# A change to a kernel

A Trainium2 kernel in raw Bass. Each change is traced through the code before it is run; then its result is given, and at the end why.

## The inputs

From the reference program:

~~~python
kernel_name = 'mk_xattn_ffn_d4_seqx_r4_ba49c8'
~~~

The reference program's inputs, by name, type and shape:

~~~text
x: float32 [2, 1024, 256]
ctx_1024: float32 [2, 77, 256]
L0_xattn_Wq: float32 [256, 1024]
L0_xattn_Wkv: float32 [256, 2048]
L0_xattn_Wo: float32 [1024, 256]
L0_xattn_ln1_w: float32 [256]
L0_xattn_ln1_b: float32 [256]
L0_xattn_ln2_w: float32 [256]
L0_xattn_ln2_b: float32 [256]
L0_ffn_Wg: float32 [256, 8]
L0_ffn_bg: float32 [8]
L0_ffn_W1: float32 [8, 256, 256]
L0_ffn_b1: float32 [8, 256]
L0_ffn_W2: float32 [8, 256, 256]
L0_ffn_b2: float32 [8, 256]
L1_xattn_Wq: float32 [256, 256]
L1_xattn_bq: float32 [256]
L1_xattn_Wkv: float32 [512, 256]
L1_xattn_bkv: float32 [512]
L1_xattn_Wo: float32 [256, 256]
L1_xattn_bo: float32 [256]
L1_ffn_router_w: float32 [8, 256]
L1_ffn_router_b: float32 [8]
L1_ffn_temperature: float32 [1]
L1_ffn_wg: float32 [8, 256, 512]
L1_ffn_wp: float32 [8, 256, 512]
L1_ffn_wo: float32 [8, 512, 256]
L2_xattn_wq: float32 [256, 256]
L2_xattn_bq: float32 [256]
L2_xattn_wk: float32 [256, 256]
L2_xattn_bk: float32 [256]
L2_xattn_wv: float32 [256, 256]
L2_xattn_bv: float32 [256]
L2_xattn_wo: float32 [256, 256]
L2_xattn_bo: float32 [256]
L2_ffn_ln1_w: float32 [256]
L2_ffn_ln2_w: float32 [256]
L2_ffn_wq: float32 [256, 256]
L2_ffn_wk: float32 [256, 256]
L2_ffn_wv: float32 [256, 256]
L2_ffn_wo: float32 [256, 256]
L2_ffn_gate_w: float32 [8, 256]
L2_ffn_w1: float32 [8, 512, 256]
L2_ffn_w2: float32 [8, 256, 512]
L2_ffn_w3: float32 [8, 512, 256]
L3_ffn_phi: float32 [256, 64, 32]
L3_ffn_W: float32 [64, 256, 256]
L3_ffn_b: float32 [64, 256]
~~~

## The kernel

This version passes the check below. Parts that the changes do not touch are left out, as marked.

~~~python
from contextlib import ExitStack
import concourse.bass as bass
from concourse import mybir
ALU = mybir.AluOpType
ACT = mybir.ActivationFunctionType
F32 = mybir.dt.float32
F32R = mybir.dt.float32r
U32 = mybir.dt.uint32
AX = mybir.AxisListType
P = 128
B = 2
S = 1024
T = B * S
D = 256
C = D // P
CTX = 77
BLK = 512
NBLK = T // BLK
TILES = T // P
EPS = 1e-5
# ... lines 21 to 35 stand in the diff
        self.semaphores = []
        stack.callback(self.clear)
    def clear(self):
        for s in self.semaphores:
            self.nc.gpsimd.sem_clear(s)
    def sb(self, name, shape, dt=F32):
        return self.stack.enter_context(self.nc.sbuf_tensor(f"{self.stage}_{name}", shape, dt))
    def psum(self, name="banks"):
        return self.stack.enter_context(self.nc.psum_tensor(f"{self.stage}_{name}", [P, 8, BLK], F32))
    def sem(self, name):
        self.semaphores.append(self.stack.enter_context(self.nc.semaphore(f"{self.stage}_{name}")))
        return self.semaphores[-1]
def load_stage(nc, stage, pairs):
    with ExitStack() as stack:
        loaded = Scope(nc, stack, stage).sem("loaded")
        with nc.Block() as block:
            @block.sync
            def _(sp):
                for dst, src in pairs:
                    sp.dma_start(dst, src).then_inc(loaded, 16)
# ... lines 56 to 61 stand in the diff
        squared = sc.sb("squared", [P, GROUP, C, BLK])
        logvar = sc.sb("logvar", [P, GROUP, BLK])
        rstd = sc.sb("rstd", [P, GROUP, BLK])
# ... lines 65 to 67 left out
        ps = sc.psum()
        mean_ready, centred_ready, squared_ready = sc.sem("mean_ready"), sc.sem("centred_ready"), sc.sem("squared_ready")
        var_ready, log_ready, rstd_ready = sc.sem("var_ready"), sc.sem("log_ready"), sc.sem("rstd_ready")
        log2_ready, rstd2_ready, scaled = sc.sem("log2_ready"), sc.sem("rstd2_ready"), sc.sem("scaled")
        normed, shifted = sc.sem("normed"), sc.sem("shifted")
# ... lines 73 to 76 left out
        with nc.Block() as block:
# ... lines 78 to 83 left out
            def _(pe):
                def mean(n):
# ... lines 86 to 92 left out
                for n in range(-AHEAD, len(jobs)):
# ... lines 94 to 97 left out
                    w = jobs[n][3]
                    pe.wait_ge(squared_ready, n + 1)
# ... lines 100 to 105 stand in the diff
                    dve.wait_ge(*small)
                for n in range(len(jobs)) if not rms else []:
                    src, dst, t0, w = jobs[n][:4]
                    dve.wait_ge(mean_ready, n + 1)
                    dve.tensor_tensor(centred(n), src[:, :, t0:t0 + w], ps[:, n, 0:w].unsqueeze(1).broadcast_to([P, C, w]),
                                      ALU.subtract).then_inc(centred_ready, 1)
                for n, (_, dst, t0, w, scale, _, also) in enumerate(jobs):
                    if also is not None:
                        dst2, scale2 = also
                        dve.wait_ge(rstd2_ready, n + 1)
                        for c in range(C):
                            dve.scalar_tensor_tensor(out=dst2[:, c, t0:t0 + w], in0=centred(n)[:, c], scalar=scale2[:, c:c + 1],
                                                     in1=rstd2[:, n, 0:w], op0=ALU.mult, op1=ALU.mult).then_inc(scaled, 1)
# ... lines 119 to 162 left out
def norm_jobs(src, dst, scale=None, shift=None, twice=False, also=None):
    return [(src, dst, n * BLK, BLK, scale, None if shift is None else (shift, twice), also) for n in range(NBLK)]
# ... lines 165 to 171 stand in the diff
    PIECE = KEYS // 3
    PW = PIECE + 1
    KT = S // P + 1
# ... lines 175 to 179 left out
    OTHER = [slice(DH, P), slice(0, DH)]
# ... lines 181 to 184 left out
    with ExitStack() as stack:
        sc = Scope(nc, stack, "A")
# ... lines 187 to 193 left out
        part_max = sc.sb("part_max", [P, UNITS, 3])
        nmax = sc.sb("nmax", [P, UNITS])
# ... lines 196 to 202 stand in the diff
            for j in range(2):
                pool.memset(k_two[AUX[j]:AUX[j] + 1, :, j, :].bitcast(F32), 1.0).then_inc(ones_set, 1)
# ... lines 205 to 214 left out
        ps = sc.psum()
# ... lines 216 to 218 left out
        s = {n: sc.sem(n) for n in names.split()}
# ... lines 220 to 223 left out
        def units(engine, body, prologue=None):
# ... lines 225 to 234 left out
        def _(sp):
            def load_in(pair):
                sp.dma_start(wqkv[:, :, :, :], w_qkv[pair].rearrange("o p t c n -> p (o t) c n")).then_inc(s["in_loaded"], 16)
            def load_out(pair):
                sp.dma_start(wo[:, :], w_o[pair].rearrange("o p n -> p (o n)")).then_inc(s["out_loaded"], 16)
            def send_rows(m, b):
                sp.wait_ge(s["rows_ready"], m + 1)
# ... lines 242 to 244 left out
            def pair_of_units(hp, pair, following):
# ... lines 246 to 251 left out
                send_rows(2 * hp + 1, 1)
                if following is not None:
# ... lines 254 to 266 stand in the diff
                for blk in range(2):
                    for c in range(C):
# ... lines 269 to 276 left out
            def project_k(m, b):
                if isinstance(m, int) and m < 2:
                    pe.wait_ge(s["q_lo"], 2 * m + 2)
                else:
                    pe.wait_ge(s["x_added"], 2 * m - 2)
# ... lines 282 to 309 left out
            def rows(m):
# ... lines 311 to 492 left out
                dve.tensor_copy(nmax_rows[:, :], ps[0:UNITS, 7, 0:P]).then_inc(s["rows_ready"], 1)
            def add(n, b, c):
                dve.wait_ge(s["y_ps"], 2 * n + c + 1)
                part = x[:, c, b * S:(b + 1) * S]
                dve.tensor_tensor(part, part, bank_pair(6), ALU.add).then_inc(s["x_added"], 1)
# ... lines 498 to 534 left out
def chain(engine, sem):
    count = [0]
    def step(instruction):
        count[0] += 1
        instruction.then_inc(sem, 1)
        engine.wait_ge(sem, count[0])
    return step
def top_experts(dve, step, order, score, left, index, keep, firsts, onehots, tops):
    wide = [P, TILES, E]
    for k, hot in enumerate(onehots):
# ... lines 545 to 550 left out
        if k + 1 < len(onehots):
            step(dve.tensor_scalar(keep[:, :, :], hot, -1.0, 1.0, ALU.mult, ALU.add))
            step(dve.tensor_tensor(index[:, :, :], score[:, :, :], keep[:, :, :], ALU.mult))
            step(dve.tensor_scalar(keep[:, :, :], hot, -3.0e38, None, ALU.mult))
            step(dve.tensor_tensor(left[:, :, :], index[:, :, :], keep[:, :, :], ALU.add))
def moe(nc, name, kind, func, hidden, pairs, consts, x, y, t, plus, norm):
# ... lines 557 to 565 stand in the diff
    RAWS = len(t["soft_raw_loaded"])
    w_rows = t[f"{name}_w"]
    ROW = w_rows.shape[1]
    W_IN, W_OUT = pairs * C * hidden, MC * D
    PIECE = 1024
    PIECES, IN_PIECES = (W_IN + W_OUT) // PIECE, -(-W_IN // PIECE)
    biased = ROW > W_IN + W_OUT
# ... lines 573 to 593 stand in the diff
            bias_t = sc.sb("router_b", [P, E])
            small.append((bias_t[:, :], t[f"{name}_router_b"]))
            bias = bias_t[:, :]
        if kind == "sinkhorn":
            temp_t = sc.sb("temperature", [P, 1])
            small.append((temp_t[:, :], t[f"{name}_temperature"]))
# ... lines 600 to 628 stand in the diff
        h_hi = sc.sb("h_hi", [P, 2, MC, SLOT], F32R)
        h_lo = sc.sb("h_lo", [P, 2, MC, SLOT], F32R)
# ... lines 631 to 684 stand in the diff
                pool.indirect_dma_start(out=raw[:, i % RAWS, :], out_offset=None, in_=w_rows,
                                        in_offset=bass.IndirectOffsetOnAxis(ap=row_of[:, i:i + 1], axis=0))\
                    .then_inc(raw_loaded[i % RAWS], 16)
            pool.memset(ones_n[:, :], 1.0).then_inc(s["ones_ready"], 1)
            if rounds:
                pool.wait_ge(s["maxima_ready"], 1)
                pool.partition_all_reduce(colv[:, 1, :], colv[:, 0, :], P, bass.bass_isa.ReduceOp.max).then_inc(s["maxima_all"], 1)
# ... lines 692 to 718 stand in the diff
        @block.tensor
        def _(pe):
            pe.wait_ge(small_loaded, 16 * len(small))
# ... lines 722 to 726 left out
            for n in range(TILES // 2):
# ... lines 728 to 732 left out
                if n >= 4:
                    pe.wait_ge(s["tok_ready"], n - 3)
                for k in range(2):
                    for c in range(C):
                        at = 2 * n + k
                        mm = pe.transpose(ps[:, 4 + n % 4, k * D + c * P:k * D + (c + 1) * P], y[:, c, at * P:(at + 1) * P],
                                          consts["ident"][:, :])
                mm.then_inc(s["tok_ps"], 1)
            for r in range(rounds):
                pe.wait_ge(s["sums_ready"], r + 1)
                pe.matmul(ps[:, 1, 0:G], consts["ones"][:, :], colv[:, 3, :], start=True, stop=True).then_inc(s["sums_all"], 1)
# ... lines 744 to 752 stand in the diff
                    for h in range(H):
                        mm = pe.transpose(ps[:, T_BANKS[i % 2], (c * H + h) * P:(c * H + h + 1) * P],
                                          tile_in[:, i % LOADS, h, c * P:(c + 1) * P], consts["ident"][:, :])
                mm.then_inc(s["turned_ps"], 1)
# ... lines 757 to 773 left out
            def out(i):
                pe.wait_ge(s["w_lo_ready"], PIECES * i + PIECES)
                pe.wait_ge(s["h_lo_ready"], QS * (i + 1))
                if i >= 2:
                    pe.wait_ge(s["z_ready"], i - 1)
                for h in range(H):
                    k = 0
                    for m in range(MC):
                        for part, w_part in ((h_hi, 0), (h_lo, 0), (h_hi, 1)):
                            mm = pe.matmul(ps[:, OUT_BANKS[i % 2], h * D:(h + 1) * D], part[:, i % 2, m, h * P:(h + 1) * P],
# ... lines 784 to 790 stand in the diff
                for q in range(QS):
# ... lines 792 to 794 left out
                if i + 2 < SLOTS:
# ... lines 796 to 810 stand in the diff
            step = chain(dve, s["dve_step"])
# ... lines 812 to 824 left out
            dve.wait_ge(small_loaded, 16 * len(small))
# ... lines 826 to 860 left out
            dve.sem_inc(s["hot_ready"], 1)
# ... lines 862 to 888 left out
            dve.tensor_scalar(row_of[:, :], row_f[:, :], part_c[:, 0:1], None, ALU.add).then_inc(s["rows_ready"], 1)
# ... lines 890 to 892 left out
            step(dve.scalar_tensor_tensor(out=base, in0=base, scalar=float(SLOT), in1=shift, op0=ALU.mult, op1=ALU.subtract))
            step(dve.tensor_tensor(place[:, :], cum[:, :], total, ALU.subtract))
            step(dve.tensor_tensor(place[:, :], place[:, :], before, ALU.add))
# ... lines 896 to 936 stand in the diff
            def w_lo(i, j):
                dve.wait_ge(s["w_hi_ready"], PIECES * i + j + 1)
                cells = slice(j * PIECE, (j + 1) * PIECE)
                dve.tensor_tensor(w_split[:, i % 2, 1, cells], raw[:, i % RAWS, cells], w_split[:, i % 2, 0, cells].bitcast(F32),
                                  ALU.subtract).then_inc(s["w_lo_ready"], 1)
            def multiply(i, q):
                n = QS * i + q
                dve.wait_ge(s["active_ready"], n + 1)
                bank = ps[:, 1 + pairs * (n % 2) + 1, :].rearrange("p (m n) -> p m n", m=QM)
                dve.tensor_tensor(active[:, n % 2], active[:, n % 2], bank, ALU.mult).then_inc(s["product_ready"], 1)
            def h_low(i, q):
                n = QS * i + q
                dve.wait_ge(s["h_hi_ready"], n + 1)
                cells = slice(QM * q, QM * q + QM)
                dve.tensor_tensor(h_lo[:, i % 2, cells], active[:, n % 2], h_hi[:, i % 2, cells].bitcast(F32),
                                  ALU.subtract).then_inc(s["h_lo_ready"], 1)
            def leave(i):
                dve.wait_ge(s["out_ps"], i + 1)
                if i >= ZS:
                    dve.wait_ge(z_stored[i % ZS], stored_before[i % ZS] + 16 * H * (i // ZS))
                bank = ps[:, (5, 6)[i % 2], :].rearrange("p (h d) -> p h d", h=H)
                if biased:
# ... lines 959 to 968 stand in the diff
                more = list(range(PIECES)) if i + 1 < SLOTS else []
# ... lines 970 to 978 left out
                for j in more[IN_PIECES:]:
# ... lines 980 to 995 stand in the diff
                act.wait_ge(s["act_asked"], n)
                act.activation(out, in_, f).then_inc(s["act_done"], 1)
            act.wait_ge(s["by_expert_ps"], 1)
            act.activation(logits_t[:, :], ps[:, 0, :], ACT.Copy).then_inc(s["by_expert_ready"], 1)
            for n in range(TILES // 2):
                act.wait_ge(s["tok_ps"], n + 1)
                act.activation(y_tok[:, 2 * n:2 * n + 2, 0:D], ps[:, 4 + n % 4, :].rearrange("p (k d) -> p k d", k=2),
                               ACT.Copy).then_inc(s["tok_ready"], 1)
# ... lines 1004 to 1007 left out
            def hi(i):
                act.wait_ge(s["turned_ps"], i + 1)
# ... lines 1010 to 1013 left out
            def w_hi(i, j):
# ... lines 1015 to 1018 left out
                cells = slice(j * PIECE, (j + 1) * PIECE)
                act.activation(w_split[:, i % 2, 0, cells], raw[:, i % RAWS, cells], ACT.Copy).then_inc(s["w_hi_ready"], 1)
            def activate(i, q):
# ... lines 1022 to 1025 left out
                bank = ps[:, 1 + pairs * (n % 2), :].rearrange("p (m n) -> p m n", m=QM)
                if biased:
                    for m in range(QM):
                        at = W_IN + W_OUT + QM * q + m
# ... lines 1030 to 1055 left out
def context_attention(nc, name, consts, x, y, ctx, t):
    DH = 16
# ... lines 1058 to 1066 left out
    with ExitStack() as stack:
        sc = Scope(nc, stack, name)
# ... lines 1069 to 1091 left out
        ps = sc.psum()
# ... lines 1093 to 1097 left out
        Q, ROWS = "q", "rows"
# ... lines 1099 to 1103 left out
        def rows_of(r):
            return slice(RG * r, RG * r + RG)
        def half_of(h):
# ... lines 1107 to 1280 left out
            def add(blk, c):
                dve.wait_ge(s["y_ps"], C * blk + c + 1)
                part = x[:, c, blk * BLK:(blk + 1) * BLK]
                dve.scalar_tensor_tensor(out=part, in0=ps[:, y_bank(blk, c), :], scalar=out_bias[:, c:c + 1], in1=part,
                                         op0=ALU.add, op1=ALU.add).then_inc(s["x_added"], 1)
# ... lines 1286 to 1316 left out
def self_attention(nc, consts, h, r, t):
    GROUPS, NH, DH = 4, 4, 16
    HR = P // 2
    KT = S // P
# ... lines 1321 to 1326 left out
    den, y_out, both, spread, value, piece, now, rows = "den", "y", "both", "spread", "value", "piece", "now", "rows"
# ... lines 1328 to 1367 left out
        sc = Scope(nc, stack, "F1")
# ... lines 1369 to 1383 left out
        raw = sc.sb("raw", [P, S])
# ... lines 1385 to 1388 left out
        ps = sc.psum()
# ... lines 1390 to 1393 left out
        def rows_of(hd):
            return slice(HR * (hd % 2), HR * (hd % 2) + HR)
# ... lines 1396 to 1653 left out
def align_stage(nc, consts, x, y, ctx, t):
    CK = 16
    W = S // CK
    SLOTS = CTX + CK - 1
    PAD = CK - 1
    ROWS = CTX + 2 * PAD
    LANES = 32 * B
# ... lines 1661 to 1670 left out
    with ExitStack() as whole:
# ... lines 1672 to 1679 left out
            norm = sc.sb("norm", [CTX, B])
# ... lines 1681 to 1756 left out
        with ExitStack() as stack:
            sc = Scope(nc, stack, "G2")
            move = sc.sb("move", [LANES, 2, SLOTS + 1, W + 1])
            left = sc.sb("left", [LANES, SLOTS + 1, W + 1])
# ... lines 1761 to 1800 left out
            def _(dve):
# ... lines 1802 to 1830 left out
                for i, n in enumerate(reversed(range(SLOTS))):
# ... lines 1832 to 1835 left out
                    cells = bass.AP(row.tensor, row.offset, [list(row.ap[0]), [1, 2], [1, W]])
# ... lines 1837 to 1847 left out
                    dve.tensor_tensor(part, part, ps[:, C * n:C * n + C, :], ALU.add).then_inc(s["x_added"], 1)
# ... lines 1849 to 1861 left out
def slots_stage(nc, consts, x, y, t, phi, phi_loaded, out):
    N, PS = 64, 32
    SL = N * PS
    Q = SL // BLK
    TB = S // P
    G = SL // P
    GE = P // PS
    assert G == TILES
    slots_dram = nc.dram_tensor("slots", [B, P, C, SL], F32).ap()
    with ExitStack() as outer:
        oc = Scope(nc, outer, "H")
        y_tok = oc.sb("y_tok", [P, TILES, D])
# ... lines 1874 to 1886 left out
        with ExitStack() as stack:
# ... lines 1888 to 1911 left out
            def _(pe):
# ... lines 1913 to 1919 left out
                                              y[:, c, tile * P:(tile + 1) * P], consts["ident"][:, :])
                    mm.then_inc(s["turned_ps"], 1)
                def gather(n):
                    q, m = steps[n]
                    pe.wait_ge(s["dispatch_ready"], B * n + B)
                    if n == 0:
                        pe.wait_ge(s["turned"], TURNS)
                    if m == 0 and q:
                        pe.wait_ge(s["staged_ready"], B * q)
                    for b in range(B):
                        for c in range(C):
                            mm = pe.matmul(ps[:, 4 + C * b + c, :], y_tok[:, b * TB + m, c * P:(c + 1) * P],
                                           dispatch[:, n % 2, b, :], start=m == 0, stop=m == TB - 1)
                    mm.then_inc(s["slots_ps"], 1)
# ... lines 1934 to 1961 left out
            def _(dve):
                def stage_out(q, b):
                    dve.wait_ge(s["slots_ps"], TB * (q + 1))
                    to = staged[:, b]
                    if q == Q - 1:
                        to = slots[b][:, :, q * BLK:(q + 1) * BLK]
# ... lines 1968 to 2001 left out
        with ExitStack() as stack:
# ... lines 2003 to 2016 left out
            def _(sp):
                def load(i):
                    if i >= RING:
                        sp.wait_ge(s["experts_ps"], i - RING + 1)
                        sp.wait_ge(s["made_ready"], B * (i - RING + 1))
                    if i:
                        sp.dma_start(w[i % RING][:, :, :, :], t["H_w"][order[i]]).then_inc(w_loaded[i % RING], 16)
                    sp.dma_start(bias[:, i % RING, :], t["H_b"][order[i]]).then_inc(bias_loaded[i % RING], 16)
                load(0)
                for q in range(Q - 1):
                    load(q + 1)
                    for b in range(B):
                        cells = (slice(None), slice(None), slice(q * BLK, (q + 1) * BLK))
# ... lines 2030 to 2092 left out
        with ExitStack() as stack:
            sc = Scope(nc, stack, "H3")
            RING = 4
            BT = BLK // P
            HALVES = S // BLK
# ... lines 2098 to 2111 left out
            def _(sp):
                for blk in range(NBLK):
                    sp.wait_ge(s["x_added"], blk + 1)
                    cells = (slice(None), slice(None), slice(blk * BLK, (blk + 1) * BLK))
# ... lines 2116 to 2130 left out
                def add(b):
                    dve.wait_ge(s["used"], HALVES * G * (b + 1))
                    for half in range(HALVES):
                        blk = b * HALVES + half
                        part = x[:, :, blk * BLK:(blk + 1) * BLK]
                        dve.tensor_tensor(part, part, ps[:, C * blk:C * blk + C, :], ALU.add).then_inc(s["x_added"], 1)
# ... lines 2137 to 2149 left out
            def _(pe):
                for n, (b, g, half) in enumerate(parts):
# ... lines 2152 to 2154 left out
                    for c in range(C):
                        bank = ps[:, C * (b * HALVES + half) + c, :]
                        hi, lo = (made[:, m % (RING // 2), low, c, :] for low in range(2))
                        pe.matmul(bank, hi, share[:, n % RING, 0, :], start=g == 0, stop=False)
                        pe.matmul(bank, hi, share[:, n % RING, 1, :], start=False, stop=False)
                        mm = pe.matmul(bank, lo, share[:, n % RING, 0, :], start=False, stop=g == G - 1)
                    mm.then_inc(s["used"], 1)
# ... lines 2162 to 2168 stand in the diff
        x = sc.sb("x", [P, C, T])
# ... lines 2170 to 2178 stand in the diff
        with ExitStack() as layer:
# ... lines 2180 to 2187 stand in the diff
            small = [(consts["mean"][:, :], t["c_mean"]), (consts["eps"][:, :], t["c_eps"])] \
                + [(v[:, :], t["L0_xattn_" + k]) for k, v in lnw.items()]
            loads = [(*small[0], small_loaded)] + [(x[x_block(n)], t["x"][x_block(n)], x_loaded[n]) for n in range(NBLK)] \
                + [(dst, src, small_loaded) for dst, src in small[1:]] + [(ctx[:, :, :], t["ctx"], ctx_loaded)] \
                + [(consts[n][:, :], t["c_" + n], ctx_loaded) for n in ("ident", "ones")]
            arrivals = [[(small_loaded, 16 * len(small)), (x_loaded[n], 16)] for n in range(NBLK)] + [[(ctx_loaded, 48)]]
            jobs = norm_jobs(x, y, scale=lnw["ln2_w"], shift=lnw["ln2_b"], twice=True) \
                + [(ctx, ctx_n, 0, B * CTX, lnw["ln1_w"], (lnw["ln1_b"], False), None)]
# ... lines 2196 to 2202 stand in the diff
        moe(nc, "D", "sinkhorn", ACT.Relu, 2 * D, 2, consts, x, y, t, [y],
            lambda early: norm_stage(nc, "nD", consts, norm_jobs(x, y), early=early))
        context_attention(nc, "E", consts, x, y, ctx, t)
        with ExitStack() as layer:
            ls = Scope(nc, layer, "F0")
            r = ls.sb("r", [P, C, T])
            lnw = {k: ls.sb(k, [P, C]) for k in ("ln1_w", "ln2_w")}
            lnw_loaded = ls.sem("lnw_loaded")
# ... lines 2211 to 2217 left out
        with ExitStack() as layer:
            ls = Scope(nc, layer, "H0")
# ... lines 2220 to 2223 left out
def lay_out(np, i):
    def feat(a):
        return a.T.reshape(-1, P, a.shape[0]).transpose(1, 0, 2)
    def rows(w):
# ... lines 2228 to 2232 left out
    def everywhere(v):
        return np.broadcast_to(v, (P,) + v.shape)
# ... lines 2235 to 2239 left out
    t = {"x": feat(i["x"].reshape(T, D)), "ctx": feat(i["ctx_1024"].reshape(B * CTX, D)),
         "c_mean": np.full((P, P), 1.0 / D, np.float32), "c_ident": np.eye(P, dtype=np.float32),
         "c_ones": np.ones((P, P), np.float32), "c_eps": everywhere(np.array([EPS, EPS * EPS], np.float32)),
         "c_before": np.triu(np.ones((P, P), np.float32), 1), "c_part": np.arange(P, dtype=np.float32).reshape(P, 1),
         "c_slots": everywhere(np.arange(0, T, SLOT, dtype=np.float32)),
# ... lines 2245 to 2250 stand in the diff
    wq, wkv = i["L0_xattn_Wq"], i["L0_xattn_Wkv"]
    stacked = np.stack([wq, wkv[:, :1024], wkv[:, 1024:]])
# ... lines 2253 to 2285 left out
    place = np.zeros((P, 4, 2, P), np.float32)
# ... lines 2287 to 2325 left out
~~~

## The check

Each version is built for the chip and then run in the instruction-level simulator with its race detector on. The run must end, and the outputs must be finite and agree with the reference within bounds. A version can fail by a data race, a semaphore race, a deadlock, NaN or inf, wrong values, a read of memory that it has not written, or a refusal by the build. The simulator fills memory that was never written with NaN and refuses most reads of bytes that still belong to an earlier tile.

## Change 1, to the kernel above

~~~diff
--- before.py
+++ after.py
@@ -21,15 +21,9 @@
 E = 8
 SLOT = 256
 MOE_CHOICES = {"B": 1, "D": 2, "F": 2}
-ROUTE = {1: 1, 2: 5}
 def slots_of(choices):
     return (choices * T + E * (SLOT - 1)) // SLOT
 SLOTS_MAX = slots_of(2)
-def zero_rows(engine, cells, zeros, zeroed):
-    flat = cells.rearrange("(p r) d -> p (r d)", p=P)
-    run = max(n for n in range(1, BLK + 1) if flat.shape[1] % n == 0)
-    cells = flat.rearrange("p (k n) -> p k n", n=run)
-    engine.dma_start(cells, zeros[:, 0:run].unsqueeze(1).broadcast_to(list(cells.shape))).then_inc(zeroed, 16)
 class Scope:
     def __init__(self, nc, stack, stage):
         self.nc, self.stack, self.stage = nc, stack, stage
@@ -56,6 +50,7 @@
                 sp.wait_ge(loaded, 16 * len(pairs))
 def norm_stage(nc, stage, consts, jobs, rms=False, early=(), arrivals=None, small=None, meanwhile=None):
     GROUP = 5
+    FILLING = 8
     assert len(jobs) <= GROUP
     with ExitStack() as stack:
         sc = Scope(nc, stack, stage)
@@ -100,6 +95,8 @@
                     for c in range(C):
                         mm = pe.matmul(ps[:, n, 0:w], consts["mean"][:, :], squared[:, n, c, 0:w], start=c == 0, stop=c == C - 1)
                     mm.then_inc(var_ready, 1)
+                for _ in range(FILLING):
+                    pe.matmul(ps[:, GROUP, :], consts["mean"][:, :], squared[:, 0, 0, :], start=True, stop=True)
             @block.vector
             def _(dve):
                 if small:
@@ -165,7 +162,7 @@
 def wait(engine, semaphore, value):
     if not isinstance(value, int) or value > 0:
         engine.wait_ge(semaphore, value)
-def latent_attention(nc, consts, x, a, ctx_n, w_qkv, w_o, t, zeros, slots_zeroed, norm):
+def latent_attention(nc, consts, x, a, ctx_n, w_qkv, w_o, norm):
     HP = 8
     DH = 64
     KEYS = S + CTX
@@ -196,7 +193,6 @@
         nmax_rows = sc.sb("nmax_rows", [UNITS, P], F32R)
         zeroed, ones_set, in_loaded, out_loaded = (sc.sem(n) for n in "zeroed ones_set in_loaded out_loaded".split())
         def clear(pool):
-            pool.memset(zeros[:, :], 0.0)
             for buf in (k_two, q_two, k_one):
                 pool.memset(buf[:, :, :, :].bitcast(F32), 0.0).then_inc(zeroed, 1)
             pool.wait_ge(zeroed, 3)
@@ -254,13 +250,9 @@
                     send_rows(2 * hp + 2, 0)
             send_rows(0, 0)
             pair_of_units(0, None, slice(1, 2))
-            zero_rows(sp, t["scratch_D_in"], zeros, slots_zeroed)
             with sp.Fori(1, HP - 1) as hp:
                 pair_of_units(hp, bass.ds(hp, 1), bass.ds(hp + 1, 1))
             pair_of_units(HP - 1, slice(HP - 1, HP), None)
-            zero_rows(sp, t["scratch_B_in"], zeros, slots_zeroed)
-            zero_rows(sp, t["scratch_F_in"], zeros, slots_zeroed)
-            sp.wait_ge(slots_zeroed, 16 * len(MOE_CHOICES))
         @block.tensor
         def _(pe):
             def project(operand, b):
@@ -557,9 +549,7 @@
     K = 1 if kind == "top1" else 2
     KT = K * TILES
     N = E * KT
-    SLOTS, XC = slots_of(K), ROUTE[K]
-    DW = D + XC
-    FIRST_EXPERT, SWAP, OTHER = D, slice(D + 1, D + 3), slice(D + 3, D + 5)
+    SLOTS = slots_of(K)
     MOST = T // SLOT
     G = B * E
     MC = hidden // P
@@ -573,21 +563,25 @@
     QM = 2
     QS = MC // QM
     H = SLOT // P
-    GATHERS, ZS, LOADS = 2, 3, 3
+    HALVES = SLOTS * H
+    ZS, LOADS = 3, len(t["soft_tile_loaded"])
+    MARK_RUNS = 4
+    RUN = KT // MARK_RUNS
+    ROUND = 8388608.0
     BT = BLK // P
     ER = P // NBLK
     rounds = 3 if kind == "sinkhorn" else 0
     wide = [P, TILES, E]
-    slots_dram, made_dram = t[f"scratch_{name}_in"], t[f"scratch_{name}_out"]
+    y_dram, made_dram = t[f"scratch_{name}_in"], t[f"scratch_{name}_out"]
     with ExitStack() as stack:
         sc = Scope(nc, stack, name)
         router_w = sc.sb("router_w", [P, C, ER])
         order = sc.sb("order", [P, E])
         tri = sc.sb("tri", [P, P])
         steps_c, tiles_c, part_c = sc.sb("steps_c", [P, MOST]), sc.sb("tiles_c", [P, SLOTS]), sc.sb("part_c", [P, 1])
-        token_c, slot_c = sc.sb("token_c", [P, TILES]), sc.sb("slot_c", [P, SLOTS, H])
+        token_c, slot_c, count_c = sc.sb("token_c", [P, TILES]), sc.sb("slot_c", [P, HALVES]), sc.sb("count_c", [P, P])
         small = [(router_w[:, :, :], t[f"{name}_router_w"]), (order[:, :], t["c_order"]), (tri[:, :], t["c_before"]),
-                 (token_c[:, :], t["c_token"]), (slot_c[:, :, :], t["c_slot"][:, 0:SLOTS * H].rearrange("p (i h) -> p i h", h=H)),
+                 (token_c[:, :], t["c_token"]), (slot_c[:, :], t["c_slot"][:, 0:HALVES]), (count_c[:, :], t["c_count"]),
                  (steps_c[:, :], t["c_slots"][:, 0:MOST]), (tiles_c[:, :], t["c_tiles"][:, 0:SLOTS]), (part_c[:, :], t["c_part"])]
         bias = temperature = None
         if f"{name}_router_b" in t:
@@ -600,29 +594,32 @@
             temperature = temp_t[:, 0:1]
         small_loaded = sc.sem("small_loaded")
         norm([(dst, src, small_loaded) for dst, src in small])
-        logits_t = sc.sb("logits_t", [P, BLK])
-        score, left, index, keep, expd = (sc.sb(n, wide) for n in ("score", "left", "index", "keep", "expd"))
-        hot = sc.sb("hot", [P, E, K, TILES])
-        rowv = sc.sb("rowv", [P, 10, TILES])
-        colv = sc.sb("colv", [P, 5, G])
-        temp = sc.sb("temp", [P, 2])
-        ones_n = sc.sb("ones_n", [P, N])
-        cum, place = sc.sb("cum", [P, N]), sc.sb("place", [P, N])
-        per_e = sc.sb("per_e", [P, 5, E])
-        fits = sc.sb("fits", [P, E, MOST])
-        over = sc.sb("over", [P, SLOTS, E])
-        expert_f, row_f = sc.sb("expert_f", [P, SLOTS]), sc.sb("row_f", [P, SLOTS])
         row_of = sc.sb("row_of", [P, SLOTS], U32)
-        slot_f = sc.sb("slot_f", [P, KT])
-        slot_of = sc.sb("slot_of", [P, KT], U32)
-        group_expert = sc.sb("group_expert", [P, SLOTS])
-        choice = sc.sb("choice", [P, SLOTS, H, 1])
-        route = sc.sb("route", [P, SLOTS, H, 2])
-        dest_of = sc.sb("dest_of", [P, SLOTS, H], U32)
-        y_tok = sc.sb("y_tok", [P, TILES, DW])
+        dest_of, token_of = sc.sb("dest_of", [P, HALVES], U32), sc.sb("token_of", [P, HALVES], U32)
+        gate_of = sc.sb("gate_of", [P, SLOTS, H, 1])
+        y_tok = sc.sb("y_tok", [P, TILES, D])
         raw = sc.sb("raw", [P, RAWS, ROW])
         w_split = sc.sb("w_split", [P, 2, 2, PIECES * PIECE], F32R)
-        tile_in = sc.sb("tile_in", [P, LOADS, H, DW])
+        with ExitStack() as routing:
+            rs = Scope(nc, routing, name)
+            logits_t = rs.sb("logits_t", [P, BLK])
+            score, left, index, keep, expd = (rs.sb(n, wide) for n in ("score", "left", "index", "keep", "expd"))
+            hot = rs.sb("hot", [P, E, K, TILES])
+            rowv = rs.sb("rowv", [P, 10, TILES])
+            colv = rs.sb("colv", [P, 5, G])
+            temp = rs.sb("temp", [P, 2])
+            ones_n = rs.sb("ones_n", [P, N])
+            cum, place = rs.sb("cum", [P, N]), rs.sb("place", [P, N])
+            per_e = rs.sb("per_e", [P, 5, E])
+            fits = rs.sb("fits", [P, E, MOST])
+            over = rs.sb("over", [P, SLOTS, E])
+            expert_f, row_f = rs.sb("expert_f", [P, SLOTS]), rs.sb("row_f", [P, SLOTS])
+            slot_f = rs.sb("slot_f", [P, KT])
+            half_of = rs.sb("half_of", [P, 3, KT])
+            row_in, own = rs.sb("row_in", [P, KT]), rs.sb("own", [P, KT])
+            in_row, in_half = rs.sb("in_row", [P, KT, P]), rs.sb("in_half", [P, KT, K, HALVES])
+            dest_f, back_f, token_f = (rs.sb(n, [P, HALVES]) for n in ("dest_f", "back_f", "token_f"))
+        tile_in = sc.sb("tile_in", [P, LOADS, H, D])
         y_hi = sc.sb("y_hi", [P, 2, C, SLOT], F32R)
         y_lo = sc.sb("y_lo", [P, 2, C, SLOT], F32R)
         active = sc.sb("active", [P, 2, QM, SLOT])
@@ -631,54 +628,49 @@
         z = sc.sb("z", [P, ZS, H, D])
         ps = sc.psum()
         names = """by_expert_ps by_expert_ready logits_ps dve_step act_asked act_done maxima_ready maxima_all sums_ready sums_all
-                   ones_ready tok_ps tok_ready hot_ready prefix_ps rows_ready slots_ready plus_added
+                   ones_ready tok_ps tok_ready hot_ready prefix_ps rows_ready y_stored marked table_ps tokens_ready plus_added
                    turned_ps hi_ready lo_ready w_hi_ready w_lo_ready hidden_ps active_ready product_ready
-                   h_hi_ready h_lo_ready out_ps z_ready chosen swapped routed dest_ready back_ps x_added"""
+                   h_hi_ready h_lo_ready out_ps z_ready dest_ready summed back_ps x_added"""
         s = {n: sc.sem(n) for n in names.split()}
         raw_loaded, raw_before = t["soft_raw_loaded"], [16 * n for n in t["soft_fetches"]]
-        scattered, scattered_before = t["soft_scattered"], 16 * t["soft_scatters"][0]
+        tile_loaded, loaded_before = t["soft_tile_loaded"], [16 * n for n in t["soft_gathers"]]
         z_stored, stored_before = t["soft_z_stored"], [16 * n for n in t["soft_stores"]]
         for n in range(RAWS):
             t["soft_fetches"][n] += len(range(n, SLOTS, RAWS))
-        t["soft_scatters"][0] += KT
+        for n in range(LOADS):
+            t["soft_gathers"][n] += H * len(range(n, SLOTS, LOADS))
         for n in range(ZS):
             t["soft_stores"][n] += H * len(range(n, SLOTS, ZS))
-        tile_loaded = [sc.sem(f"tile_loaded{n}") for n in range(LOADS)]
         back_loaded = [sc.sem(f"back_loaded{n}") for n in range(NBLK)]
         product_ready = s["product_ready"] if pairs == 2 else s["active_ready"]
         hot_flat = hot[:, :, :, :].rearrange("p e k t -> p (e k t)")
         hots = [hot[:, :, k, :].rearrange("p e t -> p t e") for k in range(K)]
-        taken = y_tok[:, :, 0:D]
+        spent = raw[:, :, :].rearrange("p r w -> p (r w)")[:, 0:(K - 1) * TILES * D].rearrange("p (n d) -> p n d", d=D)
         block = stack.enter_context(nc.Block())
         def weight_in(i, which, pair, c, m):
             at = (pair * C + c) * hidden + m * P
             return w_split[:, i % 2, which, at:at + P]
         def weight_out(i, which, m):
             return w_split[:, i % 2, which, W_IN + m * D:W_IN + (m + 1) * D]
-        def rows_of(dram, i):
-            return dram[i * SLOT:(i + 1) * SLOT, :].rearrange("(h p) d -> p h d", p=P)
+        def taken(g, k):
+            at = (g * K + k) * BT
+            return (y_tok[:, at:at + BT, :] if at < TILES else spent[:, at - TILES:at - TILES + BT, :])
         def stored_count(n):
             return stored_before[n] + 16 * H * len(range(n, SLOTS, ZS))
         def from_tokens(g, k):
             return made_dram[k * T + g * BLK:k * T + (g + 1) * BLK, :].rearrange("(n p) d -> p n d", p=P)
         @block.sync
         def _(sp):
-            def load(i):
-                if i >= LOADS:
-                    sp.wait_ge(s["turned_ps"], i - LOADS + 1)
-                    sp.wait_ge(s["dest_ready"], i - LOADS + 1)
-                sp.dma_start(tile_in[:, i % LOADS], rows_of(slots_dram, i)).then_inc(tile_loaded[i % LOADS], 16)
-            sp.wait_ge(scattered, scattered_before + 16 * KT)
-            for i in range(SLOTS):
-                load(i)
+            for g in range(NBLK):
+                sp.wait_ge(s["tok_ready"], BT // 2 * (g + 1))
+                sp.dma_start(y_dram[g * BLK:(g + 1) * BLK, :].rearrange("(n p) d -> p n d", p=P),
+                             y_tok[:, g * BT:(g + 1) * BT, :]).then_inc(s["y_stored"], 16)
+            sp.wait_ge(s["y_stored"], 16 * NBLK)
             for n in range(ZS):
                 sp.wait_ge(z_stored[n], stored_count(n))
             for g in range(NBLK):
-                if g >= GATHERS:
-                    sp.wait_ge(s["back_ps"], g - GATHERS + 1)
                 for k in range(K):
-                    at = ((g % GATHERS) * K + k) * BT
-                    sp.dma_start(taken[:, at:at + BT, :], from_tokens(g, k)).then_inc(back_loaded[g], 16)
+                    sp.dma_start(taken(g, k), from_tokens(g, k)).then_inc(back_loaded[g], 16)
         @block.gpsimd
         def _(pool):
             def fetch(i):
@@ -692,27 +684,33 @@
             pool.wait_ge(s["rows_ready"], 1)
             for i in range(RAWS - 1):
                 fetch(i)
-            pool.wait_ge(s["slots_ready"], 1)
-            pool.wait_ge(s["tok_ready"], TILES // 2)
-            for k in range(K):
-                for n in range(TILES):
-                    if k * TILES + n == KT // 2:
-                        fetch(RAWS - 1)
-                    pool.indirect_dma_start(out=slots_dram, in_=y_tok[:, n, :], in_offset=None,
-                                            out_offset=bass.IndirectOffsetOnAxis(ap=slot_of[:, k * TILES + n:k * TILES + n + 1], axis=0))\
-                        .then_inc(scattered, 16)
+            def gather(i):
+                if i >= LOADS:
+                    pool.wait_ge(s["turned_ps"], i - LOADS + 1)
+                for h in range(H):
+                    at = i * H + h
+                    pool.indirect_dma_start(out=tile_in[:, i % LOADS, h, :], out_offset=None, in_=y_dram,
+                                            in_offset=bass.IndirectOffsetOnAxis(ap=token_of[:, at:at + 1], axis=0))\
+                        .then_inc(tile_loaded[i % LOADS], 16)
+            pool.wait_ge(s["y_stored"], 16 * NBLK)
+            pool.wait_ge(s["tokens_ready"], 1)
+            for i in range(LOADS):
+                gather(i)
+            fetch(RAWS - 1)
+            pool.wait_ge(s["dest_ready"], 1)
             def store(i):
                 pool.wait_ge(s["z_ready"], i + 1)
-                pool.wait_ge(s["dest_ready"], i + 1)
                 for h in range(H):
+                    at = i * H + h
                     pool.indirect_dma_start(out=made_dram, in_=z[:, i % ZS, h, :], in_offset=None,
-                                            out_offset=bass.IndirectOffsetOnAxis(ap=dest_of[:, i, h:h + 1], axis=0))\
+                                            out_offset=bass.IndirectOffsetOnAxis(ap=dest_of[:, at:at + 1], axis=0))\
                         .then_inc(z_stored[i % ZS], 16)
             for i in range(RAWS, SLOTS):
                 pool.wait_ge(s["w_lo_ready"], PIECES * (i - RAWS + 1))
                 if biased:
                     pool.wait_ge(s["z_ready"], i - RAWS + 1)
                 fetch(i)
+                gather(i)
                 store(i - RAWS)
             for i in range(SLOTS - RAWS, SLOTS):
                 store(i)
@@ -744,9 +742,14 @@
             pe.wait_ge(s["hot_ready"], 1)
             pe.matmul(ps[:, 2, 0:N], tri[:, :], hot_flat, start=True, stop=True)
             pe.matmul(ps[:, 3, 0:N], consts["ones"][:, :], hot_flat, start=True, stop=True).then_inc(s["prefix_ps"], 1)
+            for r in range(KT):
+                pe.wait_ge(s["marked"], r // RUN + 1)
+                mm = pe.matmul(ps[:, 2, 0:K * HALVES], in_row[:, r, :], in_half[:, r, :, :].rearrange("p k n -> p (k n)"),
+                               start=r == 0, stop=r == KT - 1)
+            mm.then_inc(s["table_ps"], 1)
             T_BANKS, OUT_BANKS = (0, 7), (5, 6)
             def turn(i):
-                pe.wait_ge(tile_loaded[i % LOADS], 16 * (i // LOADS + 1))
+                pe.wait_ge(tile_loaded[i % LOADS], loaded_before[i % LOADS] + 16 * H * (i // LOADS + 1))
                 if i >= 2:
                     pe.wait_ge(s["lo_ready"], i - 1)
                 for c in range(C):
@@ -784,7 +787,6 @@
                                            weight_out(i, w_part, m), start=k == 0, stop=k == 3 * MC - 1)
                             k += 1
                 mm.then_inc(s["out_ps"], 1)
-            pe.wait_ge(s["slots_ready"], 1)
             for i in range(2):
                 turn(i)
             for i in range(SLOTS):
@@ -796,15 +798,16 @@
                     turn(i + 2)
             out(SLOTS - 1)
             for g in range(NBLK):
-                pe.wait_ge(back_loaded[g], 16 * K)
+                if K == 1:
+                    pe.wait_ge(back_loaded[g], 16)
+                else:
+                    pe.wait_ge(s["summed"], g + 1)
                 if g >= 2:
                     pe.wait_ge(s["x_added"], g - 1)
                 for n in range(BT):
                     for c in range(C):
-                        for k in range(K):
-                            at = ((g % GATHERS) * K + k) * BT + n
-                            mm = pe.matmul(ps[:, 1 + C * (g % 2) + c, n * P:(n + 1) * P], taken[:, at, c * P:(c + 1) * P],
-                                           consts["ident"][:, :], start=k == 0, stop=k == K - 1)
+                        mm = pe.transpose(ps[:, 1 + C * (g % 2) + c, n * P:(n + 1) * P], taken(g, 0)[:, n, c * P:(c + 1) * P],
+                                          consts["ident"][:, :])
                 mm.then_inc(s["back_ps"], 1)
         @block.vector
         def _(dve):
@@ -896,41 +899,43 @@
             step(dve.tensor_tensor(by_e(place[:, :]), by_e(place[:, :]), base.unsqueeze(2).broadcast_to([P, E, KT]), ALU.add))
             step(dve.tensor_tensor(place[:, :], place[:, :], hot_flat, ALU.mult))
             step(dve.tensor_reduce(slot_f[:, :], place[:, :].rearrange("p (e r) -> p r e", e=E), AX.X, ALU.add))
-            dve.wait_ge(s["tok_ready"], TILES // 2)
+            step(dve.tensor_scalar(half_of[:, 0, :], slot_f[:, :], 1.0 / P, 0.5 / P - 0.5, ALU.mult, ALU.add))
+            step(dve.tensor_scalar(half_of[:, 1, :], half_of[:, 0, :], ROUND, None, ALU.add))
+            step(dve.tensor_scalar(half_of[:, 2, :], half_of[:, 1, :], -ROUND, None, ALU.add))
+            step(dve.scalar_tensor_tensor(out=row_in[:, :], in0=half_of[:, 2, :], scalar=float(-P), in1=slot_f[:, :],
+                                          op0=ALU.mult, op1=ALU.add))
             for k in range(K):
-                to = y_tok[:, :, D] if K == 1 else rowv[:, 5 + k, :]
-                step(dve.scalar_tensor_tensor(out=to, in0=token_c[:, :], scalar=float((k - K) * T),
-                                              in1=slot_f[:, k * TILES:(k + 1) * TILES], op0=ALU.add, op1=ALU.subtract))
-            if K == 2:
-                step(dve.tensor_copy(y_tok[:, :, FIRST_EXPERT], rowv[:, 7, :]))
-                for k, (to_first, to_other) in enumerate(((rowv[:, 5, :], rowv[:, 6, :]), (rowv[:, 3, :], rowv[:, 4, :]))):
-                    step(dve.tensor_tensor(y_tok[:, :, D + 1 + k], to_first, to_other, ALU.subtract))
-                    step(dve.tensor_copy(y_tok[:, :, D + 3 + k], to_other))
-            dve.tensor_copy(slot_of[:, :], slot_f[:, :]).then_inc(s["slots_ready"], 1)
-            step(dve.tensor_scalar(group_expert[:, :], expert_f[:, :], -1.0, float(E), ALU.mult, ALU.add))
-            for n in range(NBLK):
+                cells = slice(k * TILES, (k + 1) * TILES)
+                step(dve.scalar_tensor_tensor(out=own[:, cells], in0=token_c[:, :], scalar=float((k - K) * T),
+                                              in1=slot_f[:, cells], op0=ALU.add, op1=ALU.subtract))
+            gates = rowv[:, 3:5, :].rearrange("p k n -> p (k n)")
+            for n in range(MARK_RUNS):
+                cells = slice(n * RUN, (n + 1) * RUN)
+                at_half = [P, RUN, HALVES]
+                step(dve.tensor_tensor(in_half[:, cells, 0, :], count_c[:, 0:HALVES].unsqueeze(1).broadcast_to(at_half),
+                                       half_of[:, 2, cells].unsqueeze(2).broadcast_to(at_half), ALU.is_equal))
+                if K == 2:
+                    step(dve.tensor_tensor(in_half[:, cells, 1, :], in_half[:, cells, 0, :],
+                                           gates[:, cells].unsqueeze(2).broadcast_to(at_half), ALU.mult))
+                step(dve.tensor_tensor(in_half[:, cells, 0, :], in_half[:, cells, 0, :],
+                                       own[:, cells].unsqueeze(2).broadcast_to(at_half), ALU.mult))
+                dve.tensor_tensor(in_row[:, cells, :], count_c[:, :].unsqueeze(1).broadcast_to([P, RUN, P]),
+                                  row_in[:, cells].unsqueeze(2).broadcast_to([P, RUN, P]), ALU.is_equal).then_inc(s["marked"], 1)
+            def find_rows():
+                dve.wait_ge(s["table_ps"], 1)
+                step(dve.scalar_tensor_tensor(out=dest_f[:, :], in0=ps[:, 2, 0:HALVES], scalar=float(K * T), in1=slot_c[:, :],
+                                              op0=ALU.add, op1=ALU.add))
+                step(dve.tensor_scalar(back_f[:, :], dest_f[:, :], float(T), float(-T), ALU.is_ge, ALU.mult))
+                step(dve.tensor_tensor(token_f[:, :], dest_f[:, :], back_f[:, :], ALU.add))
+                dve.tensor_scalar(token_of[:, :], token_f[:, :], float(T - 1), None, ALU.min).then_inc(s["tokens_ready"], 1)
+                if K == 2:
+                    step(dve.tensor_copy(gate_of[:, :, :, 0].rearrange("p i h -> p (i h)"), ps[:, 2, HALVES:2 * HALVES]))
+                dve.tensor_copy(dest_of[:, :], dest_f[:, :]).then_inc(s["dest_ready"], 1)
+            def add_more(n):
                 cells = (slice(None), slice(None), slice(n * BLK, (n + 1) * BLK))
                 for more in plus:
                     dve.tensor_tensor(x[cells], x[cells], more[cells], ALU.add).then_inc(s["plus_added"], 1)
-            def find_rows(i):
-                dve.wait_ge(tile_loaded[i % LOADS], 16 * (i // LOADS + 1))
-                rows = tile_in[:, i % LOADS]
-                if K == 1:
-                    own = rows[:, :, D]
-                else:
-                    dve.tensor_scalar(choice[:, i], rows[:, :, FIRST_EXPERT:FIRST_EXPERT + 1], group_expert[:, i:i + 1], None,
-                                      ALU.is_equal).then_inc(s["chosen"], 1)
-                    dve.wait_ge(s["chosen"], i + 1)
-                    dve.tensor_tensor(route[:, i], rows[:, :, SWAP], choice[:, i].broadcast_to([P, H, 2]),
-                                      ALU.mult).then_inc(s["swapped"], 1)
-                    dve.wait_ge(s["swapped"], i + 1)
-                    dve.tensor_tensor(route[:, i], route[:, i], rows[:, :, OTHER], ALU.add).then_inc(s["routed"], 1)
-                    dve.wait_ge(s["routed"], i + 1)
-                    own = route[:, i, :, 0]
-                dve.scalar_tensor_tensor(out=dest_of[:, i, :], in0=own, scalar=float(K * T), in1=slot_c[:, i, :],
-                                         op0=ALU.add, op1=ALU.add).then_inc(s["dest_ready"], 1)
             def lo(i):
-                find_rows(i)
                 dve.wait_ge(s["hi_ready"], i + 1)
                 dve.tensor_tensor(y_lo[:, i % 2], ps[:, (0, 7)[i % 2], :].rearrange("p (c n) -> p c n", c=C),
                                   y_hi[:, i % 2].bitcast(F32), ALU.subtract).then_inc(s["lo_ready"], 1)
@@ -959,10 +964,11 @@
                     extra = raw[:, i % RAWS, W_IN + W_OUT + MC:ROW].unsqueeze(1).broadcast_to([P, H, D])
                     left = dve.tensor_tensor(z[:, i % ZS], bank, extra, ALU.add)
                 else:
-                    left = dve.tensor_tensor(z[:, i % ZS], bank, route[:, i, :, 1:2].broadcast_to([P, H, D]), ALU.mult)
+                    left = dve.tensor_tensor(z[:, i % ZS], bank, gate_of[:, i, :, :].broadcast_to([P, H, D]), ALU.mult)
                 left.then_inc(s["z_ready"], 1)
             for j in range(PIECES):
                 w_lo(0, j)
+            find_rows()
             lo(0)
             lo(1)
             for i in range(SLOTS):
@@ -980,16 +986,25 @@
                     w_lo(i + 1, j)
                 if i + 2 < SLOTS:
                     lo(i + 2)
+                if 1 <= i <= NBLK:
+                    add_more(i - 1)
             leave(SLOTS - 1)
             def add(g):
                 dve.wait_ge(s["back_ps"], g + 1)
                 part = x[:, :, g * BLK:(g + 1) * BLK]
                 dve.tensor_tensor(part, part, ps[:, 1 + C * (g % 2):1 + C * (g % 2) + C, :], ALU.add).then_inc(s["x_added"], 1)
-            for g in range(NBLK):
-                add(g)
-            dve.wait_ge(s["x_added"], NBLK)
+            def sum_up(g):
+                dve.wait_ge(back_loaded[g], 16 * K)
+                dve.tensor_tensor(taken(g, 0), taken(g, 0), taken(g, 1), ALU.add).then_inc(s["summed"], 1)
             if plus:
                 dve.wait_ge(s["plus_added"], NBLK * len(plus))
+            for g in range(NBLK):
+                if K == 2:
+                    sum_up(g)
+                if g:
+                    add(g - 1)
+            add(NBLK - 1)
+            dve.wait_ge(s["x_added"], NBLK)
         @block.scalar
         def _(act):
             def answer(n, out, in_, f):
@@ -2162,7 +2177,7 @@
 def program(nc, t, out):
     t = dict(t)
     for name, K in MOE_CHOICES.items():
-        t[f"scratch_{name}_in"] = nc.dram_tensor(f"moe_in_{name}", [slots_of(K) * SLOT, D + ROUTE[K]], F32).ap()
+        t[f"scratch_{name}_in"] = nc.dram_tensor(f"moe_in_{name}", [T, D], F32).ap()
         t[f"scratch_{name}_out"] = nc.dram_tensor(f"moe_out_{name}", [K * T + slots_of(K) * SLOT, D], F32).ap()
     with ExitStack() as stack:
         sc = Scope(nc, stack, "g")
@@ -2170,9 +2185,9 @@
         y = sc.sb("y", [P, C, T])
         ctx = sc.sb("ctx", [P, C, B * CTX])
         t["soft_raw_loaded"] = [sc.sem(f"raw_loaded{n}") for n in range(3)]
-        t["soft_scattered"] = sc.sem("scattered")
+        t["soft_tile_loaded"] = [sc.sem(f"tile_loaded{n}") for n in range(3)]
         t["soft_z_stored"] = [sc.sem(f"z_stored{n}") for n in range(3)]
-        t["soft_fetches"], t["soft_scatters"], t["soft_stores"] = [0, 0, 0], [0], [0, 0, 0]
+        t["soft_fetches"], t["soft_gathers"], t["soft_stores"] = [0, 0, 0], [0, 0, 0], [0, 0, 0]
         names = ["mean", "ident", "ones"]
         consts = {n: sc.sb(n, [P, P]) for n in names}
         consts["eps"] = sc.sb("eps", [P, 2])
@@ -2180,8 +2195,7 @@
             ls = Scope(nc, layer, "A0")
             ctx_n = ls.sb("ctx_n", [P, C, B * CTX])
             lnw = {k: ls.sb(k, [P, C]) for k in ("ln1_w", "ln1_b", "ln2_w", "ln2_b")}
-            zeros = ls.sb("zeros", [P, BLK])
-            slots_zeroed, small_loaded, ctx_loaded = ls.sem("slots_zeroed"), ls.sem("small_loaded"), ls.sem("ctx_loaded")
+            small_loaded, ctx_loaded = ls.sem("small_loaded"), ls.sem("ctx_loaded")
             x_loaded = [ls.sem(f"x_loaded{n}") for n in range(NBLK)]
             def x_block(n):
                 return slice(None), slice(None), slice(n * BLK, (n + 1) * BLK)
@@ -2196,7 +2210,7 @@
             def latents_norm(early, meanwhile):
                 norm_stage(nc, "nA", consts, jobs, early=loads + early, arrivals=arrivals,
                            small=(small_loaded, 16 * len(small)), meanwhile=meanwhile)
-            latent_attention(nc, consts, x, y, ctx_n, t["A_wqkv"], t["A_wo"], t, zeros, slots_zeroed, latents_norm)
+            latent_attention(nc, consts, x, y, ctx_n, t["A_wqkv"], t["A_wo"], latents_norm)
         moe(nc, "B", "top1", ACT.Gelu, D, 1, consts, x, y, t, [],
             lambda early: norm_stage(nc, "nB", consts, norm_jobs(x, y), early=early))
         context_attention(nc, "C", consts, x, y, ctx, t)
@@ -2245,6 +2259,7 @@
          "c_tiles": everywhere(np.arange(SLOTS_MAX, dtype=np.float32)),
          "c_token": np.arange(T, dtype=np.float32).reshape(TILES, P).T,
          "c_slot": np.arange(SLOTS_MAX * SLOT, dtype=np.float32).reshape(-1, P).T,
+         "c_count": everywhere(np.arange(P, dtype=np.float32)),
          "c_order": everywhere(np.arange(E, 0, -1, dtype=np.float32))}
     for k in ("ln1_w", "ln1_b", "ln2_w", "ln2_b"):
         t["L0_xattn_" + k] = column(i["L0_xattn_" + k])
~~~

### Trace

1. The diff, hunk by hunk.
   - `ROUTE`, `zero_rows`, `zeros` and `slots_zeroed` go, with their waits.
   - `norm_stage`: eight `FILLING` matmuls into bank 5, reading `squared[:, 0, 0, :]`.
   - `moe` constants: `HALVES`, `MARK_RUNS`, `RUN`, `ROUND = 8388608.0`. Input `count_c` is added.
   - Routing buffers move into a nested `ExitStack` that closes before `tile_in` is allocated.
   - Semaphores: `y_stored`, `marked`, `table_ps`, `tokens_ready`, `summed`, and global `tile_loaded` with running counts.
   - sync: stores `y_tok` to `y_dram`, later reads `made_dram` through `taken`.
   - gpsimd: the scatter becomes `gather(i)`; `store` uses a 2-D `dest_of`.
   - tensor: table matmuls in bank 2; the return is a transpose.
   - vector: `half_of`, `row_in`, `own`, marks, `find_rows()`, `add_more`, `sum_up`.
   - `program` and `lay_out`: scratch shape `[T, D]`, `c_count`.

2. Filler matmuls. At most five jobs use `ps[:, n]`, banks 0 to 4, and the filler writes bank 5. Job 0 is printed with width `BLK` in `norm_jobs`, and its squares were waited for by `pe.wait_ge(squared_ready, n + 1)`. All bytes read are therefore written. Nothing printed reads bank 5. No increment follows the fillers, so their end rests on the block's end, which is not printed.

3. Do the reused routing bytes collide? Words per partition for D (K=2, SLOTS = 6136 // 256 = 23, HALVES = 46), assuming the freed space is reused from its start: `logits_t` 0-512, five score buffers to 1152, `hot` to 1408, `rowv` to 1568, then small buffers to about 2950, `in_row` to about 7050, `in_half` to about 9990, and `dest_f`, `back_f`, `token_f` to about 10130. Over these lie `tile_in` 0-1536, `y_hi` to 2560, `y_lo` to 3584, `active` to 4608, `h_hi` to 6656, `h_lo` to 8704, `z` to 10240.
   - `tile_in` is first written after `tokens_ready`, which follows all DVE reads of `score`, `hot` and `rowv`, and `table_ps`, hence the PE reads.
   - `dest_f` is read after `tokens_ready` by `dve.tensor_copy(dest_of[:, :], dest_f[:, :])`, but it lies under `z`, which DVE writes in `leave` only after its wait for `out_ps`, and PE's `out` matmuls wait for `h_lo_ready` from DVE instructions after that copy.
   - For B, `dest_f` is at about 4790, under `h_hi` (4608-5632). ScalarE writes that only after the hidden work on `y_lo`, and `lo(0)` follows `find_rows()` on DVE, whose queue the Trainium skill calls strict FIFO.
   No collision is found.

4. PSUM bank 2. The prefix matmul writes it and DVE reads it before `marked`. The table group starts with `start=r == 0` and ends at r = KT-1. It needs K*HALVES = 92 columns, within 512. With KT=16, RUN=4: r=0 waits for 1, r=7 for 2, r=15 for 4; four increments exist. DVE waits for `table_ps` before reading. This closes.

5. Gather and store counts. For B, SLOTS = 4088 // 256 = 15 and LOADS = 3. Slot 0 adds 2 × 16 = 32 to `tile_loaded[0]`, and `turn(0)` awaits `loaded_before + 16*H*1` = 32. Slot 3 awaits 64, and `gather(3)` first waits for `turned_ps` 1. Slot 14 uses ring entry 2 and awaits 160, which is five gathers of 32. `soft_gathers` grows by H × 5 = 10 per entry, matching 160. Where PE places `out(i-1)` relative to `turn(i+2)` is left out, so a cycle with `z_ready` cannot be excluded fully.

6. Table values, filled case. `own` is token + (k-K)T - slot, and `dest_f` adds K*T + slot, giving token + kT. An empty slot gives K*T + slot, inside `made_dram`'s K*T + SLOTS*256 rows. Token indices are reduced by T and clamped to 2047, inside `y_dram`. Correctness needs every occupied slot to be marked exactly once.

7. Does the rounding give the right half for every slot? The lines are `slot_f * (1.0 / P) + (0.5 / P - 0.5)`, then `+ ROUND`, then `- ROUND`, each stored as fp32.
   - Slot 200: 1.5625 - 0.49609375 = 1.06640625. Adding 2^23 rounds to 8388609, so half 1. Correct, since at or above 2^23 the fp32 spacing is 1.
   - Slot 3839: 29.9921875 - 0.49609375 = 29.496, so half 29. Correct.
   - Slot 64: 0.5 - 0.49609375 = 0.0039, so half 0. Correct.
   - Slot 0: 0 - 0.49609375. The sum is 8388607.50390625, below 2^23, where fp32 spacing is 0.5. The nearest value is 8388607.5. Subtracting `ROUND` leaves -0.5, not 0.
   - Slot 31: 0.2421875 - 0.49609375 = -0.25390625. The sum is 8388607.746, nearest 8388607.5, so -0.5 again.
   - Slot 32: 0.25 - 0.49609375 = -0.24609375, which rounds to 8388608, so half 0.
   Slots 0 to 31 therefore receive half -0.5.

8. Consequence. `in_half[..., 0, :]` compares `count_c` (0, 1, 2, ...) with -0.5 and is zero in every column. `row_in` becomes slot + 64, so `in_row` marks rows 64 to 95, but multiplying by a zero row of `in_half` adds nothing. The table at rows 0 to 31 of half 0 stays 0, and `dest_f` there is K*T + slot, the spare region. The tokens really assigned to these slots have no row that writes their result.

9. Are slots 0 to 31 occupied? The slot numbers index from 0: the old code scattered to rows `slot_of` of a dram of `SLOTS * SLOT` rows, and `slot_c` runs from 0. The expert bases are packed multiples of `SLOT`, so the first nonempty expert begins at slot 0. The base computation is partly left out. With 2048 tokens over eight experts, that expert holding over 31 tokens is ordinary, and even one token suffices for a loss.

10. What then reads the lost rows? In stage B, `from_tokens(g, 0)` reads all rows g*512 to g*512+511 of `made_dram`, 0 to 2047 in total. That buffer is never zeroed; only `z` stores write it, and up to 32 token rows have no store. The check says that such memory holds NaN. It is loaded into `y_tok`, transposed by PE and added to `x` by `add(g)`. NaN enters `x`, is normalised and spreads downstream.

11. Remaining places. For K=2, `taken(2, 0)` has at = 16 and lies in `spent`: 16 × 256 = 4096 words, available in three raw rows of at least 3072. The sync queue waits for all stores before those loads, so the raw readers are done. `summed` precedes the PE transposes of that group. `gate_of` is written before `dest_ready`.

12. Weighing. The rounding error in step 7 is certain on every schedule and is met in the first expert stage. Its visible form is NaN from rows of `made_dram` that nothing wrote. The fill with NaN makes a non-finite value the likelier report. The unprinted PE order in step 5 is only possible. The forecast is a failure by NaN.

Verdict before the run: it produces NaN or inf (chance of passing: 4 in 100).

### Result

The version produced NaN or inf.

~~~text
NonfiniteError: moe_out_B has 8192 nan elements, 6.25%
~~~

## Trying a fix

Step 7 found it: slots 0 to 31 give half -0.5, since `ROUND = 8388608.0` leaves their sums under 2^23. The message's 8192 NaN are 32 rows of 256; 6.25% fits one 512-row `from_tokens` load of `moe_out_B`. `ROUND` needs unit spacing on both sides.

~~~diff
--- before.py
+++ after.py
@@ -568,5 +568,5 @@
     MARK_RUNS = 4
     RUN = KT // MARK_RUNS
-    ROUND = 8388608.0
+    ROUND = 12582912.0
     BT = BLK // P
     ER = P // NBLK
~~~

Around 1.5 × 2^23 the fp32 spacing is 1 on both sides. The offsets inside a half run from -0.49609375 to +0.49609375, so every slot rounds to its own half without a tie, and subtracting `ROUND` is exact. No buffer or count changes. What remains is a second fault that the NaN hid: the two-choice gates, `spent` over `raw`, or the partly unprinted order of the return. The pass is likely. Chance of passing: 86 in 100.

The patched version passed the check.

The run confirms that `ROUND = 12582912.0` cures the fault: the whole check passes in the simulator, though the patched version was not run on a chip. The patch gives up nothing of the change and adds no wait. The forecast's doubts about the gates, `spent` and the return did not show in this run, though no hunk was tested alone. The printed code shows no second place with this rounding.

## Why change 1 failed

The deciding rule is fp32 arithmetic applied to the code's constants: spacing is 0.5 just below 2^23 and 1 from there up to 2^24, while `ALU.is_equal` against whole numbers forgives no half. Before the change nothing was rounded this way: `slot_f` itself became the scatter row, and each row carried its own destination.

A chip would be harmed too: the Trainium skill's VectorE page gives fp32 compute, and in stage B 32 tokens would receive whatever the DRAM held (not run).

The trace in hindsight. The forecast was right. Step 7 decided it, with the bound at exactly slots 0 to 31; step 8 followed it to the missing rows. The run bears out that these slots were occupied, which step 9 inferred with the base lines left out.

The last two sentences of step 10, from "It is loaded into `y_tok`" to "spreads downstream", follow the code correctly but go further than the run did. The run reported the NaN in `moe_out_B` itself, so it most likely ended at the load, before any transpose or add to `x`.

Step 5 left a cycle open because the order of PE work is left out. The patched version keeps that code and completes, which settles the doubt for the simulator. Step 2 left the end of the fillers resting on an unprinted block end; the patched version passes with them in place. No second fault was named, and none showed.

To carry over. When rounding is done by adding and subtracting a large fp32 constant, test the smallest, possibly negative, argument: 2^23 has spacing 0.5 just below it, while 1.5 × 2^23 has spacing 1 on both sides. Where the result feeds an equality match, a half-integer silently drops its entry.
